# A change to a kernel

A Trainium2 kernel in Tile for eight cores. Each change is traced through the code before it is run; then its result is given, and at the end why.

## The inputs

From the reference program:

~~~python
kernel_name = 'mk_hybrid_d1_jaxref_r8_50ffb7'
~~~

The reference program's inputs, by name, type and shape, before any split over the cores:

~~~text
L0_attn_a_x: bfloat16 [16, 256, 128]
L0_attn_a_Wq: bfloat16 [128, 128]
L0_attn_a_Wk: bfloat16 [128, 128]
L0_attn_a_Wv: bfloat16 [128, 128]
L0_attn_a_Wo: bfloat16 [128, 128]
L0_attn_a_bo: bfloat16 [128]
L0_attn_a_rel_emb: bfloat16 [32, 16]
L0_attn_b_Wq: bfloat16 [128, 1024]
L0_attn_b_Wkv: bfloat16 [128, 2048]
L0_attn_b_Wout: bfloat16 [1024, 128]
L0_attn_b_bout: bfloat16 [128]
L0_ffn_gate_w: bfloat16 [16, 128]
L0_ffn_Wg: bfloat16 [16, 256, 128]
L0_ffn_Wu: bfloat16 [16, 256, 128]
L0_ffn_Wd: bfloat16 [16, 128, 256]
L0_ffn_Ws_g: bfloat16 [256, 128]
L0_ffn_Ws_u: bfloat16 [256, 128]
L0_ffn_Ws_d: bfloat16 [128, 256]
~~~

## The kernel

This version passes the check below. Lines that stand in the diff are not repeated here, as marked.

~~~python
import math
import ml_dtypes
import numpy as np
import concourse.bass as bass
from concourse import mybir
from concourse.ap import AP
F32 = mybir.dt.float32
BF = mybir.dt.bfloat16
FH = mybir.dt.float16
FR = mybir.dt.float32r
U32 = mybir.dt.uint32
ACTF = mybir.ActivationFunctionType
OP = mybir.AluOpType
# ... lines 14 to 19 stand in the diff
def _const_arrays():
    cols = {}
    parts = []
    pos = 0
    def put(name, a):
        nonlocal pos
        full = np.zeros((128, a.shape[1]), np.float32)
        full[: a.shape[0]] = a
        cols[name] = (pos, a.shape[1])
        parts.append(full)
        pos += a.shape[1]
    put("ident", np.eye(128, dtype=np.float32))
    put("rev", np.eye(128, dtype=np.float32)[::-1])
    split = pos
    p = np.arange(128)
    put("triu", (p[:, None] <= p[None, :]).astype(np.float32))
    e = np.arange(16)
    put("wmask", np.tile((e[None, None, :] == 4 * np.arange(4)[None, :, None] + (p // 32)[:, None, None]).reshape(128, 64), (1, 1)).astype(np.float32))
    put("slot", np.tile(np.repeat(np.arange(1, 33, dtype=np.float32), 16)[None, :], (128, 1)))
    pair = (p % 32) // 2
    inv = 1.0 / 10000.0 ** (np.arange(0, 32, 2, dtype=np.float64) / 32)
    ang = np.arange(256)[None, :] * inv[pair][:, None]
    put("cos", np.cos(ang))
    put("sin", np.sin(ang) * np.where(p % 2 == 0, -1.0, 1.0)[:, None])
    n = np.arange(384) - 127
    nn = np.maximum(n, 1).astype(np.float32)
    large = 16 + (np.log(nn / np.float32(16)).astype(np.float32) / np.float32(math.log(8.0)) * np.float32(16)).astype(np.int32)
    bucket = np.where(n < 16, np.maximum(n, 0), np.minimum(large, 31))
    oh = np.zeros((33, 384), np.float32)
    for m in range(384):
        if n[m] >= 0:
            oh[bucket[m], m] = 1.0
# ... lines 52 to 67 stand in the diff
        self.per, self.wk, self.sm, self.ps2, self.ps1 = pools
    def cst(self, name, rows=128):
        o, w = self.cols[name]
        return self.ct[0:rows, o : o + w]
    def setup(self):
        nc, per, ins = self.nc, self.per, self.ins
        arr, self.cols, cut, buck = _const_arrays()
        xb = per.tile([128, 4, 128], BF, name="xb")
        xs = ins["L0_attn_a_x"][:].rearrange("b (s p) d -> p b s d", p=128)
        self.ct = per.tile([128, arr.shape[1]], BF, name="ct")
        tab = nc.inline_tensor(arr, name="cst_tab")
        btab = nc.inline_tensor(buck, name="cst_bucket")
        bk = per.tile([33, 384], BF, name="bk")
        rel = per.tile([33, 16], BF, name="rel")
# ... lines 82 to 100 stand in the diff
        nc.vector.memset(self.onesf[:], 1.0)
        self.va = []
        for b in range(2):
            v = per.tile([128, 2, 16, 18], FH, name=f"va{b}")
            nc.vector.memset(v[:], 1.0)
            self.va.append(v)
        self.wkm = per.tile([128, 4, 128], BF, name="wkm")
        nc.vector.memset(self.wkm[:], 0.0)
        for k in range(4):
            nc.vector.tensor_copy(
                self.wkm[:, k].rearrange("p (g k e) -> p g k e", g=4, k=4)[:, :, k, :],
                wa[:, 1, :].rearrange("p (g k e) -> p g k e", g=4, k=4)[:, :, k, :],
            )
# ... lines 114 to 129 stand in the diff
            nc.sync.dma_start_transpose(out=t[:], in_=src)
            return t
        nc.sync.dma_start(out=self.ct[:, cut:], in_=tab[:, cut:])
        self.gwT = transposed("gwT", ins["L0_ffn_gate_w"][:], 16, 128)
        self.wsg = transposed("wsg", ins["L0_ffn_Ws_g"][:], 256, 128)
        self.wsu = transposed("wsu", ins["L0_ffn_Ws_u"][:], 256, 128)
        self.wg = transposed("wg", ins["L0_ffn_Wg"][:].rearrange("e f d -> (e f) d"), 4096, 128)
        self.wu = transposed("wu", ins["L0_ffn_Wu"][:].rearrange("e f d -> (e f) d"), 4096, 128)
        self.wsd = transposed("wsd", ins["L0_ffn_Ws_d"][:], 128, 256)
        self.wd = transposed("wd", ins["L0_ffn_Wd"][:].rearrange("e d f -> (e d) f"), 2048, 256)
        wq = per.tile([128, 1024], BF, name="wq")
        nc.sync.dma_start(out=wq[:], in_=ins["L0_attn_b_Wq"][:])
        wkv = per.tile([128, 2048], BF, name="wkv")
        nc.sync.dma_start(out=wkv[:], in_=ins["L0_attn_b_Wkv"][:])
        self.wo = per.tile([128, 8, 128], BF, name="wo")
        nc.sync.dma_start(out=self.wo[:], in_=ins["L0_attn_b_Wout"][:].rearrange("(c p) d -> p c d", p=128))
        self.wqk = (wq, wkv)
        self.wv = wkv
    def consts_a(self):
        nc, per = self.nc, self.per
        self.identf = per.tile([128, 128], F32, name="identf")
        nc.vector.tensor_copy(self.identf[:], self.cst("ident"))
    def consts_late(self):
        nc, per = self.nc, self.per
        self.woa = per.tile([128, 128], F32, name="woa")
        nc.gpsimd.tensor_copy(self.woa[:], self.wa[:, 3, :])
# ... lines 156 to 162 stand in the diff
        for i, w in enumerate(self.wqk):
            w4 = w[:, 0:1024].rearrange("p (h v r two) -> p h v r two", h=16, v=2, two=2)
            o = self.wrot[:, i].rearrange("p v (h r two) -> p v h r two", h=16, two=2)
            nc.gpsimd.tensor_copy(o[:, 0], w4[:, :, 0])
            nc.gpsimd.tensor_copy(o[:, 1, :, :, 0], w4[:, :, 0, :, 1])
            nc.gpsimd.tensor_copy(o[:, 1, :, :, 1], w4[:, :, 0, :, 0])
# ... lines 169 to 189 stand in the diff
        for s in range(2):
            self.nc.tensor.transpose(pt[:, s * 128 : s * 128 + 128], in_=xn[:, s, :], identity=self.identf[:])
        return pt[:, 0:256]
    def transpose_to(self, dst, srcs, copy, dtype=BF):
        pt = self.ps1.tile([128, 1024], dtype, name="pj")
        n = len(srcs) * 128
        for i, s in enumerate(srcs):
            self.nc.tensor.transpose(pt[:, i * 128 : i * 128 + 128], in_=s, identity=self.identh[:] if dtype == FH else self.cst("ident"))
        copy(dst, pt[:, 0:n])
    def row_max_neg(self, mx):
        nc = self.nc
        nm = self.sm.tile([128, 2, 16], BF, name="nm")
        nc.vector.tensor_scalar(nm[:], mx[:], scalar1=-1.0, scalar2=None, op0=OP.mult)
        pt = self.ps1.tile([128, 1024], BF, name="pj")
        for qt in range(2):
            nc.tensor.transpose(pt[0:16, qt * 128 : qt * 128 + 128], in_=nm[:, qt, :], identity=self.cst("ident"))
        o = self.wk.tile([128, 256], BF, name="nmT")
        nc.vector.memset(o[:], 0.0)
        nc.vector.tensor_copy(o[0:16, :], pt[0:16, 0:256])
        return o
    def pick(self, h):
# ... lines 211 to 219 stand in the diff
        pt = self.ps1.tile([128, 512], F32, name="pj")
        nc.tensor.matmul(pt[0:1, 0:1], lhsT=bad[:], rhs=self.ones[:, 0:1], start=True, stop=True)
        nc.vector.tensor_copy(flag, pt[0:1, 0:1])
    def attn_a(self, b, safe):
        nc, wk, sm = self.nc, self.wk, self.sm
        x, va = self.x[b], self.va[b]
        xT = self.flip(self.norm(b, F32, mult=8 ** 0.5))
        hi = wk.tile([128, 256], BF, name="hi")
        lo = wk.tile([128, 256], BF, name="lo")
# ... lines 229 to 248 stand in the diff
            mx = sm.tile([128, 2, 16], F32, name="mx")
            for qt in range(2):
                nk = 128 * (qt + 1)
                for k in range(4):
                    for gp in range(2):
                        sc = self.ps2.tile([128, 2, 512], F32, name="sc")
                        for gg in range(2):
                            g = 2 * gp + gg
                            h = 4 * g + k
# ... lines 258 to 264 stand in the diff
        pT = wk.tile([128, 16, 384], FH, name="pTa", tag="pT")
        for k in range(4):
            for gp in range(2):
                sc = self.ps2.tile([128, 2, 512], F32, name="sc")
                h0 = 8 * gp + k
                for gg in range(2):
                    h = h0 + 4 * gg
                    nc.tensor.matmul(sc[:, gg, 0:256], lhsT=rev, rhs=self.tp[:, h, :], start=True, stop=False, skip_group_check=True)
                    nc.tensor.matmul(sc[:, gg, 256:384], lhsT=rev, rhs=self.tp[:, h, 0:128], start=False, stop=False, skip_group_check=True)
# ... lines 274 to 286 stand in the diff
                    for s in range(2):
                        for kk in range(2):
                            nc.tensor.matmul(pv[:, s * 128 : s * 128 + 128], lhsT=hl[kk][:, s * 128 : s * 128 + 128], rhs=self.wa[:, 2, :], start=kk == 0, stop=kk == 1)
# ... lines 290 to 296 stand in the diff
            av = self.ps1.tile([128, 512], F32, name="pj")
            for h in range(16):
                for kt in range(qt + 1):
                    o = qt * 128 if kt == 0 else 256
                    nc.tensor.matmul(av[:, h * 10 : h * 10 + 8], lhsT=pT[:, h, o : o + 128], rhs=va[:, kt, h, 0:8], start=kt == 0, stop=False, skip_group_check=True)
                    nc.tensor.matmul(av[:, h * 10 : h * 10 + 9], lhsT=pT[:, h, o : o + 128], rhs=va[:, kt, h, 8:17], start=False, stop=kt == qt, skip_group_check=True)
# ... lines 303 to 309 stand in the diff
        po = self.ps1.tile([128, 512], F32, name="pj")
        for s in range(2):
# ... lines 312 to 325 stand in the diff
        pas = wk.tile([128, 4, 2, 256], FH, name="pas")
        for t in range(4):
            sc = self.ps2.tile([128, 2, 512], F32, name="sc")
            for i in range(2):
                for v in range(2):
                    nc.tensor.matmul(sc[:, i, v * 256 : v * 256 + 256], lhsT=self.wrot[:, i, v, t * 128 : t * 128 + 128], rhs=xt[:], start=True, stop=True)
# ... lines 332 to 338 stand in the diff
                    for i in range(2):
# ... lines 340 to 346 stand in the diff
            for c in range(2):
                nc.tensor.matmul(sc[:, c, :], lhsT=xt[:, s * 128 : s * 128 + 128], rhs=self.wv[:, 1024 + c * 512 : 1536 + c * 512], start=True, stop=True)
            (nc.scalar.copy if s == 0 else nc.vector.tensor_copy)(vb[:, s, :].rearrange("p (c n) -> p c n", c=2), sc[:])
        nmT = None
        if safe:
            mx = sm.tile([128, 2, 16], F32, name="mx")
            for qt in range(2):
                for hp in range(8):
                    sc = self.ps2.tile([128, 2, 512], F32, name="sc")
                    for hh in range(2):
                        h = 2 * hp + hh
                        t, r = h // 4, 32 * (h % 4)
                        for i, src in enumerate((rot, pas)):
                            nc.tensor.matmul(sc[:, hh, 0:256], lhsT=src[r : r + 32, t, 0, qt * 128 : qt * 128 + 128], rhs=src[r : r + 32, t, 1, :], start=i == 0, stop=i == 1, skip_group_check=True)
                    nc.vector.tensor_reduce(out=mx[:, qt, 2 * hp : 2 * hp + 2], in_=sc[:, :, 0:256], axis=AX.X, op=OP.max)
            nmT = self.row_max_neg(mx)
        pT = wk.tile([128, 16, 512], BF, name="pTb", tag="pT")
        for hp in range(8):
            sc = self.ps2.tile([128, 2, 512], F32, name="sc")
            for kt in range(2):
                for i, src in enumerate((pas, rot)):
                    for hh in range(2):
                        h = 2 * hp + hh
                        t, r = h // 4, 32 * (h % 4)
                        nc.tensor.matmul(sc[:, hh, kt * 256 : kt * 256 + 256], lhsT=src[r : r + 32, t, 1, kt * 128 : kt * 128 + 128], rhs=src[r : r + 32, t, 0, :], start=i == 0, stop=i == 1 and not safe, skip_group_check=True)
                if safe:
                    for hh in range(2):
                        nc.tensor.matmul(sc[:, hh, kt * 256 : kt * 256 + 256], lhsT=self.pick(2 * hp + hh), rhs=nmT[:], start=False, stop=True, skip_group_check=True)
# ... lines 375 to 383 stand in the diff
            for h in range(16):
# ... lines 385 to 390 stand in the diff
                for hh in range(8):
                    h = 8 * c + hh
# ... lines 393 to 442 stand in the diff
        vals = sm.tile([16, 32], F32, name="vals")
        cur = pt[0:16, 0:256]
        for r in range(4):
            v8 = vals[:, 8 * r : 8 * r + 8]
            nc.vector.max(out=v8, in_=cur)
            if r < 3:
# ... lines 449 to 455 stand in the diff
        nc.tensor.matmul(pm[:, 0:16], lhsT=self.onesf[:], rhs=dg[:], start=True, stop=True)
        ms = sm.tile([128, 2, 16], BF, name="ms")
        nc.vector.tensor_tensor(ms[:], pr[:], pm[:, 0:16].unsqueeze(1).to_broadcast([128, 2, 16]), OP.is_ge)
        pp = self.ps1.tile([128, 512], F32, name="pj")
        nc.tensor.matmul(pp[:, 0:16], lhsT=self.cst("triu"), rhs=ms[:, 0, :], start=True, stop=True)
        nc.tensor.matmul(pp[:, 16:32], lhsT=self.ones[:], rhs=ms[:, 0, :], start=True, stop=False)
# ... lines 462 to 478 stand in the diff
            for o, w in ((a, ws[0]), (u, ws[1])):
                for col, lhs, rhs, wd in rhs_of(w):
                    nc.tensor.matmul(o[:, col : col + wd], lhsT=lhs, rhs=rhs, start=True, stop=True)
            gl = wk.tile([128, 512], FH, name="gl")
            nc.scalar.activation(gl[:], a[:], ACTF.Gelu)
            return gl, u
# ... lines 485 to 496 stand in the diff
            for s in range(2):
                nc.tensor.matmul(pw[:, g * 16 : g * 16 + 16], lhsT=oh5[:, s, g], rhs=prh[:, s, :], start=s == 0, stop=s == 1)
        wm = sm.tile([128, 4, 16], F32, name="wm")
        nc.vector.tensor_tensor(wm[:].rearrange("p g e -> p (g e)"), pw[:, 0:64], self.cst("wmask"), OP.mult)
# ... lines 501 to 516 stand in the diff
            for f in range(2):
                nc.tensor.matmul(o, lhsT=hs[:, f * 256 + s * 128 : f * 256 + s * 128 + 128], rhs=self.wsd[:, f, :], start=f == 0, stop=False)
            for g in range(4):
# ... lines 520 to 526 stand in the diff
        tc.tile_pool(name="per", bufs=1) as per,
        tc.tile_pool(name="wk", bufs=2) as wk,
        tc.tile_pool(name="sm", bufs=4) as sm,
        tc.tile_pool(name="ps2", bufs=2, space=PSUM) as ps2,
# ... lines 531 to 568 stand in the diff
~~~

## The check

Each version is built for the chip and then run in the instruction-level simulator with its race detector on. The run must end, and the outputs must be finite and agree with the reference within bounds. A version can fail by a data race, a semaphore race, a deadlock, NaN or inf, wrong values, a read of memory that it has not written, or a refusal by the build. The simulator fills memory that was never written with NaN and refuses most reads of bytes that still belong to an earlier tile. Tile gives a tile its slot at its first write; tiles of one tag take their slots in the order in which the code first writes them, while other ready work may be reordered; a deadlock over slots is found when the kernel is built.

## Change 1, to the kernel above

~~~diff
--- before.py
+++ after.py
@@ -14,6 +14,7 @@
 AX = mybir.AxisListType
 PSUM = bass.MemoryType.PSUM
 NEG = -1.0e30
+LAG = 9.0
 ACTE = mybir.EngineType.Activation
 def input_shard_spec():
     return {"L0_attn_a_x": (("core_a", "core_b", "hbm"), None, None)}
@@ -52,16 +53,17 @@
         else:
             oh[32, m] = NEG
     return np.concatenate(parts, axis=1).astype(ml_dtypes.bfloat16), cols, split, oh.astype(ml_dtypes.bfloat16)
-def drive(*gens):
-    todo = []
+def chain(*gens):
     for g in gens:
-        todo.append([g, 0])
+        yield from g
+def drive(*streams):
+    todo = [[t, n, g] for n, (t, g) in enumerate(streams)]
     while todo:
-        for t in list(todo):
-            try:
-                next(t[0])
-            except StopIteration:
-                todo.remove(t)
+        cur = min(todo, key=lambda e: (e[0], e[1]))
+        try:
+            cur[0] += next(cur[2])
+        except StopIteration:
+            todo.remove(cur)
 class Gen:
     def __init__(self, tc, ins, outs, pools):
         self.tc, self.nc, self.ins, self.outs = tc, tc.nc, ins, outs
@@ -82,19 +84,23 @@
         nc.vector.memset(rel[:], 1.0)
         wa = per.tile([128, 4, 128], BF, name="wa")
         self.wa = wa
+        nc.sync.dma_start(out=bk[:], in_=btab[:])
+        nc.scalar.dma_start(out=rel[0:32, :], in_=ins["L0_attn_a_rel_emb"][:])
         nc.sync.dma_start(out=xb[:, 0:2, :], in_=xs[:, 0])
-        nc.scalar.dma_start(out=rel[0:32, :], in_=ins["L0_attn_a_rel_emb"][:])
-        nc.sync.dma_start(out=bk[:], in_=btab[:])
         nc.scalar.dma_start(out=self.ct[:, 0:cut], in_=tab[:, 0:cut])
         nc.scalar.dma_start(out=wa[:, 1, :], in_=ins["L0_attn_a_Wk"][:])
         nc.scalar.dma_start(out=wa[:, 0, :], in_=ins["L0_attn_a_Wq"][:])
         nc.scalar.dma_start(out=wa[:, 2, :], in_=ins["L0_attn_a_Wv"][:])
-        nc.sync.dma_start(out=xb[:, 2:4, :], in_=xs[:, 1])
         self.xb = xb
         self.x = [per.tile([128, 2, 128], F32, name=f"x{b}") for b in range(2)]
-        self.den = per.tile([128, 136], F32, name="den")
+        self.den = per.tile([128, 134], F32, name="den")
         self.ones = per.tile([128, 128], BF, name="ones")
         nc.vector.memset(self.ones[:], 1.0)
+        self.warm = per.tile([128, 512], BF, name="warm")
+        nc.vector.memset(self.warm[:], 1.0)
+        wp = self.ps1.tile([128, 512], F32, name="pj")
+        for _ in range(10):
+            nc.tensor.matmul(wp[:], lhsT=self.ones[:], rhs=self.warm[:], start=True, stop=True)
         self.mhalf = per.tile([128, 2], F32, name="mhalf")
         nc.vector.memset(self.mhalf[:], -0.5)
         self.onesf = per.tile([16, 128], F32, name="onesf")
@@ -114,16 +120,17 @@
         pt = self.ps1.tile([128, 512], F32, name="pj")
         nc.tensor.matmul(pt[0:16, 0:384], lhsT=rel[:], rhs=bk[:], start=True, stop=True)
         tb = per.tile([16, 384], BF, name="tb")
-        nc.scalar.copy(tb[:], pt[0:16, 0:384])
+        nc.vector.tensor_copy(tb[:], pt[0:16, 0:384])
         scr = nc.dram_tensor("toeplitz", [16, 384], BF)
         nc.sync.dma_start(out=scr[:], in_=tb[:])
         self.tp = per.tile([128, 16, 256], BF, name="tp")
         for k in range(4):
             nc.sync.dma_start(out=self.tp[:, k:16:4, :], in_=AP(scr, 384 * k, [[1, 128], [384 * 4, 4], [1, 256]]))
-        nc.scalar.dma_start(out=wa[:, 3, :], in_=ins["L0_attn_a_Wo"][:])
+        nc.sync.dma_start(out=xb[:, 2:4, :], in_=xs[:, 1])
+        nc.sync.dma_start(out=wa[:, 3, :], in_=ins["L0_attn_a_Wo"][:])
         bias = per.tile([1, 2, 128], BF, name="bias")
-        nc.scalar.dma_start(out=bias[:, 0, :], in_=ins["L0_attn_a_bo"][:].rearrange("(o d) -> o d", o=1))
-        nc.scalar.dma_start(out=bias[:, 1, :], in_=ins["L0_attn_b_bout"][:].rearrange("(o d) -> o d", o=1))
+        nc.sync.dma_start(out=bias[:, 0, :], in_=ins["L0_attn_a_bo"][:].rearrange("(o d) -> o d", o=1))
+        nc.sync.dma_start(out=bias[:, 1, :], in_=ins["L0_attn_b_bout"][:].rearrange("(o d) -> o d", o=1))
         self.bias = bias
         def transposed(name, src, rows, cols):
             t = per.tile([128, cols // 128, rows], BF, name=name)
@@ -156,7 +163,11 @@
         self.identh = per.tile([128, 128], FH, name="identh")
         nc.gpsimd.tensor_copy(self.identh[:], self.cst("ident"))
         self.gwf = per.tile([128, 16], F32, name="gwf")
-        nc.gpsimd.tensor_copy(self.gwf[:], self.gwT[:, 0, :])
+        mean = per.tile([128, 128], BF, name="mean")
+        nc.gpsimd.memset(mean[:], 1.0 / 128)
+        pt = self.ps1.tile([128, 512], F32, name="pj")
+        nc.tensor.matmul(pt[:, 0:16], lhsT=mean[:], rhs=self.gwT[:, 0, :], start=True, stop=True)
+        nc.vector.tensor_tensor(self.gwf[:], self.gwT[:, 0, :], pt[:, 0:16], OP.subtract)
     def rope_weights(self):
         nc, per = self.nc, self.per
         self.wrot = per.tile([128, 2, 3, 512], BF, name="wrot")
@@ -169,21 +180,27 @@
             nc.gpsimd.tensor_copy(o[:, 2], w4[:, :, 1])
     def load_x(self, b):
         self.nc.vector.tensor_copy(self.x[b][:], self.xb[:, 2 * b : 2 * b + 2, :])
-    def norm(self, b, dtype, mult=1.0):
-        nc, wk, sm = self.nc, self.wk, self.sm
+    def stats(self, b, mult=1.0):
+        nc, sm = self.nc, self.sm
         x = self.x[b]
         st = sm.tile([128, 2, 6], F32, name="st")
         mv = sm.tile([128, 2, 2], F32, name="mv")
         for s in range(2):
             nc.vector.bn_stats(out=st[:, s, :], in_=x[:, s, :])
+        for s in range(2):
             nc.vector.bn_aggr(out=mv[:, s, :], in_=st[:, s, :])
         ve = sm.tile([128, 2], F32, name="ve")
         nc.vector.tensor_scalar(ve[:], mv[:, :, 1], scalar1=1e-5, scalar2=mult, op0=OP.add, op1=OP.mult)
         rs = sm.tile([128, 2], F32, name="rs")
         nc.gpsimd.tensor_tensor(rs[:], ve[:], self.mhalf[:], OP.pow)
+        return mv, rs
+    def norm(self, b, dtype, mult=1.0, eng=None, st=None):
+        nc, wk = self.nc, self.wk
+        x = self.x[b]
+        mv, rs = st or self.stats(b, mult)
         xn = wk.tile([128, 2, 128], dtype, name="xn" if dtype == F32 else "xnh")
         for s in range(2):
-            nc.vector.tensor_scalar(xn[:, s, :], x[:, s, :], scalar1=mv[:, s, 0:1], scalar2=rs[:, s : s + 1], op0=OP.subtract, op1=OP.mult)
+            (eng or nc.vector).tensor_scalar(xn[:, s, :], x[:, s, :], scalar1=mv[:, s, 0:1], scalar2=rs[:, s : s + 1], op0=OP.subtract, op1=OP.mult)
         return xn
     def flip(self, xn):
         pt = self.ps1.tile([128, 512], F32, name="pj")
@@ -211,9 +228,9 @@
         return self.cst("ident")[:, h : h + 1].to_broadcast([128, 128])
     def check(self, flag):
         nc, sm = self.nc, self.sm
-        cl = self.wk.tile([128, 136], F32, name="cl", tag="den")
+        cl = self.wk.tile([128, 134], F32, name="cl", tag="den")
         nc.vector.tensor_scalar(cl[:, 0:64], self.den[:, 0:64], scalar1=1e-25, scalar2=1e3, op0=OP.max, op1=OP.min)
-        nc.vector.tensor_scalar(cl[:, 64:136], self.den[:, 64:136], scalar1=1e-25, scalar2=1e25, op0=OP.max, op1=OP.min)
+        nc.vector.tensor_scalar(cl[:, 64:134], self.den[:, 64:134], scalar1=1e-25, scalar2=1e25, op0=OP.max, op1=OP.min)
         nc.vector.tensor_tensor(cl[:], cl[:], self.den[:], OP.not_equal)
         bad = sm.tile([128, 1], BF, name="bad")
         nc.vector.tensor_reduce(out=bad[:], in_=cl[:], axis=AX.X, op=OP.max)
@@ -229,20 +246,21 @@
         nc.scalar.copy(hi[:], xT)
         nc.vector.tensor_tensor(lo[:], xT, hi[:], OP.subtract)
         hl = (hi, lo)
-        yield
+        yield 3.5
         pk = self.ps2.tile([128, 4, 256], F32, name="sc")
         for t in range(4):
             for k in range(2):
                 nc.tensor.matmul(pk[:, t, :], lhsT=self.wkm[:, t, :], rhs=hl[k][:], start=k == 0, stop=k == 1)
-        km = wk.tile([128, 4, 256], F32, name="km")
+        km = wk.tile([128, 4, 256], FR, name="km")
         for half in range(2):
             nc.scalar.copy(km[:, 2 * half : 2 * half + 2], pk[:, 2 * half : 2 * half + 2])
         pq = self.ps1.tile([128, 512], F32, name="pj")
         for k in range(2):
             nc.tensor.matmul(pq[:, 0:256], lhsT=self.wa[:, 0, :], rhs=hl[k][:], start=k == 0, stop=k == 1)
-        qT = wk.tile([128, 256], F32, name="qT")
-        nc.vector.tensor_copy(qT[:], pq[:, 0:256])
-        yield
+        qT = wk.tile([128, 2, 256], FR, name="qT")
+        nc.vector.tensor_copy(qT[:, 0], pq[:, 0:256])
+        nc.vector.tensor_tensor(qT[:, 1], pq[:, 0:256], qT[:, 0], OP.subtract)
+        yield 2.0
         rev = self.cst("rev")
         nmT = None
         if safe:
@@ -258,7 +276,8 @@
                             for kt in range(qt + 1):
                                 o = (qt - kt) * 128
                                 nc.tensor.matmul(sc[:, gg, kt * 128 : kt * 128 + 128], lhsT=self.tp[:, h, o : o + 128], rhs=rev, start=True, stop=False, skip_group_check=True)
-                                nc.tensor.matmul(sc[:, gg, kt * 128 : kt * 128 + 128], lhsT=qT[32 * g : 32 * g + 32, qt * 128 : qt * 128 + 128], rhs=km[32 * g : 32 * g + 32, k, kt * 128 : kt * 128 + 128], start=False, stop=True, skip_group_check=True)
+                                for i in range(2):
+                                    nc.tensor.matmul(sc[:, gg, kt * 128 : kt * 128 + 128], lhsT=qT[32 * g : 32 * g + 32, i, qt * 128 : qt * 128 + 128], rhs=km[32 * g : 32 * g + 32, k, kt * 128 : kt * 128 + 128], start=False, stop=i == 1, skip_group_check=True)
                         h0 = 8 * gp + k
                         nc.vector.tensor_reduce(out=mx[:, qt, h0 : h0 + 5 : 4], in_=sc[:, :, 0:nk], axis=AX.X, op=OP.max)
             nmT = self.row_max_neg(mx)
@@ -274,13 +293,11 @@
                     if safe:
                         nc.tensor.matmul(sc[:, gg, 0:256], lhsT=self.pick(h), rhs=nmT[:], start=False, stop=False, skip_group_check=True)
                         nc.tensor.matmul(sc[:, gg, 256:384], lhsT=self.pick(h), rhs=nmT[:, 128:256], start=False, stop=False, skip_group_check=True)
-                for part in range(2):
+                for kt, i in ((0, 0), (0, 1), (1, 0), (1, 1)):
                     for gg in range(2):
                         r = 32 * (2 * gp + gg)
-                        if part == 0:
-                            nc.tensor.matmul(sc[:, gg, 0:256], lhsT=km[r : r + 32, k, 0:128], rhs=qT[r : r + 32, :], start=False, stop=False, skip_group_check=True)
-                        else:
-                            nc.tensor.matmul(sc[:, gg, 256:384], lhsT=km[r : r + 32, k, 128:256], rhs=qT[r : r + 32, 128:256], start=False, stop=True, skip_group_check=True)
+                        o = sc[:, gg, 0:256] if kt == 0 else sc[:, gg, 256:384]
+                        nc.tensor.matmul(o, lhsT=km[r : r + 32, k, kt * 128 : kt * 128 + 128], rhs=qT[r : r + 32, i, kt * 128 : 256], start=False, stop=kt + i == 2, skip_group_check=True)
                 nc.scalar.activation(pT[:, h0 : h0 + 5 : 4, :], sc[:, :, 0:384], ACTF.Exp)
                 if k == 0 and gp == 0:
                     pv = self.ps1.tile([128, 512], F32, name="pj")
@@ -290,7 +307,7 @@
                     pv4 = pv[:, 0:256].rearrange("p (s h e) -> p s h e", s=2, h=16)
                     nc.scalar.activation(va[:, :, :, 0:8], pv4, ACTF.Copy, scale=8 ** 0.25)
                     nc.vector.scalar_tensor_tensor(out=va[:, :, :, 8:16], in0=pv4, scalar=8 ** 0.25, in1=va[:, :, :, 0:8], op0=OP.mult, op1=OP.subtract)
-                yield
+                yield 0.9
         rl = self.den[:, b * 32 : b * 32 + 32].rearrange("p (q h o) -> p q h o", q=2, o=1)
         at = wk.tile([128, 2, 128], F32, name="at")
         for qt in range(2):
@@ -303,7 +320,7 @@
             av4 = av[:, 0:160].rearrange("p (h e) -> p h e", e=10)
             nc.vector.reciprocal(rl[:, qt], av4[:, :, 8:9])
             nc.vector.tensor_tensor(at[:, qt].rearrange("p (h e) -> p h e", e=8), av4[:, :, 0:8], rl[:, qt].to_broadcast([128, 16, 8]), OP.mult)
-            yield
+            yield 0.9
         aTp = self.flip(at)
         aT = wk.tile([128, 256], F32, name="aT")
         nc.scalar.copy(aT[:], aTp)
@@ -312,14 +329,14 @@
             nc.tensor.matmul(po[:, s * 128 : s * 128 + 128], lhsT=aT[:, s * 128 : s * 128 + 128], rhs=self.woa[:], start=True, stop=False)
             nc.tensor.matmul(po[:, s * 128 : s * 128 + 128], lhsT=self.ones[0:1, :], rhs=self.bias[:, 0, :], start=False, stop=True)
         nc.vector.tensor_tensor(x[:].rearrange("p s d -> p (s d)"), x[:].rearrange("p s d -> p (s d)"), po[:, 0:256], OP.add)
-        yield
-    def attn_b(self, b, safe):
+        yield 1.5
+    def attn_b(self, b, safe, after=None):
         nc, wk, sm = self.nc, self.wk, self.sm
         x = self.x[b]
         xn = self.norm(b, FH)
         xt = wk.tile([128, 256], FH, name="xt")
         self.transpose_to(xt[:], [xn[:, s, :] for s in range(2)], nc.vector.tensor_copy, FH)
-        yield
+        yield 3.0
         o, _ = self.cols["cos"]
         cs = self.ct[:, o : o + 512]
         rot = wk.tile([128, 4, 2, 256], FH, name="rot")
@@ -332,7 +349,7 @@
             tmp = wk.tile([128, 2, 512], FH, name="tmp")
             nc.vector.tensor_tensor(tmp[:], sc[:], cs.unsqueeze(1).to_broadcast([128, 2, 512]), OP.mult)
             nc.gpsimd.tensor_tensor(rot[:, t, :, :], tmp[:, :, 0:256], tmp[:, :, 256:512], OP.add)
-            yield
+            yield 1.2
             if t % 2 == 1:
                 sc = self.ps2.tile([128, 2, 512], F32, name="sc")
                 for tt in range(2):
@@ -340,7 +357,7 @@
                         t2 = t - 1 + tt
                         nc.tensor.matmul(sc[:, tt, i * 256 : i * 256 + 256], lhsT=self.wrot[:, i, 2, t2 * 128 : t2 * 128 + 128], rhs=xt[:], start=True, stop=True)
                 nc.scalar.copy(pas[:, t - 1 : t + 1, :, :].rearrange("p t i q -> p t (i q)"), sc[:])
-                yield
+                yield 0.5
         vb = wk.tile([128, 2, 1024], FH, name="vb")
         def values(s):
             sc = self.ps2.tile([128, 2, 512], F32, name="sc")
@@ -375,9 +392,9 @@
             nc.scalar.activation(pT[:, 2 * hp : 2 * hp + 2, :], sc[:], ACTF.Exp, scale=0.125)
             if hp in (2, 5):
                 values(hp // 3)
-            yield
+            yield 1.0
         att = wk.tile([128, 2, 1024], FH, name="att")
-        aT = wk.tile([128, 2, 8, 128], FH, name="aTb", tag="att")
+        aT = wk.tile([128, 8, 256], FH, name="aTb", tag="att")
         lp = self.ps1.tile([128, 512], F32, name="pj")
         rl = self.den[:, 64 + b * 32 : 96 + b * 32].rearrange("p (q h o) -> p q h o", q=2, o=1)
         for qt in range(2):
@@ -385,6 +402,9 @@
                 for kt in range(2):
                     nc.tensor.matmul(lp[:, qt * 16 + h : qt * 16 + h + 1], lhsT=pT[:, h, kt * 256 + qt * 128 : kt * 256 + qt * 128 + 128], rhs=self.ones[:, 0:1], start=kt == 0, stop=kt == 1, skip_group_check=True)
         nc.vector.reciprocal(rl[:].rearrange("p q h o -> p (q h o)"), lp[:, 0:32])
+        if after:
+            after()
+        yield 1.0
         for qt in range(2):
             for c in range(2):
                 av = self.ps1.tile([128, 512], F32, name="pj")
@@ -393,50 +413,54 @@
                     for kt in range(2):
                         nc.tensor.matmul(av[:, hh * 64 : hh * 64 + 64], lhsT=pT[:, h, kt * 256 + qt * 128 : kt * 256 + qt * 128 + 128], rhs=vb[:, kt, h * 64 : h * 64 + 64], start=kt == 0, stop=kt == 1, skip_group_check=True)
                 nc.vector.tensor_tensor(att[:, qt, c * 512 : c * 512 + 512].rearrange("p (h e) -> p h e", e=64), av[:].rearrange("p (h e) -> p h e", e=64), rl[:, qt, 8 * c : 8 * c + 8, :].to_broadcast([128, 8, 64]), OP.mult)
-                yield
-            self.transpose_to(aT[:, qt, :, :].rearrange("p c q -> p (c q)"), [att[:, qt, c * 128 : c * 128 + 128] for c in range(8)], nc.scalar.copy, FH)
-            yield
-        po = self.ps1.tile([128, 512], F32, name="pj")
-        for s in range(2):
+                yield 0.7
+            self.transpose_to(aT[:, :, qt * 128 : qt * 128 + 128], [att[:, qt, c * 128 : c * 128 + 128] for c in range(8)], nc.scalar.copy, FH)
+            yield 0.5
+        po = self.ps1.tile([128, 2, 128], F32, name="pj")
+        for s in range(2):
+            for h in range(2):
+                nc.tensor.matmul(po[64 * h : 64 * h + 64, s, :], lhsT=self.identf[:, s:128:2], rhs=x[:, h, :], start=True, stop=False, skip_group_check=True, tile_position=(0, 64 * h))
             for c in range(8):
-                nc.tensor.matmul(po[:, s * 128 : s * 128 + 128], lhsT=aT[:, s, c, :], rhs=self.wo[:, c, :], start=c == 0, stop=False)
-            nc.tensor.matmul(po[:, s * 128 : s * 128 + 128], lhsT=self.ones[0:1, :], rhs=self.bias[:, 1, :], start=False, stop=True)
-        nc.vector.tensor_tensor(x[:].rearrange("p s d -> p (s d)"), x[:].rearrange("p s d -> p (s d)"), po[:, 0:256], OP.add)
-        yield
+                nc.tensor.matmul(po[:, s, :], lhsT=aT[:, c, s:256:2], rhs=self.wo[:, c, :], start=False, stop=False, skip_group_check=True)
+            nc.tensor.matmul(po[:, s, :], lhsT=self.ones[0:1, :], rhs=self.bias[:, 1, :], start=False, stop=True, skip_group_check=True)
+        nc.vector.tensor_copy(x[:], po[:])
+        yield 1.5
     def ffn(self, b, n, safe, out=None):
         nc, wk, sm = self.nc, self.wk, self.sm
         x = self.x[b]
-        xf = self.norm(b, F32)
-        xn = wk.tile([128, 2, 128], FH, name="xnh")
-        nc.gpsimd.tensor_copy(xn[:], xf[:])
-        pt = self.flip(xf)
+        pt = self.flip(x)
         xtf = wk.tile([128, 256], F32, name="xtf")
         nc.scalar.copy(xtf[:], pt)
-        xt = wk.tile([128, 256], FH, name="xt")
-        nc.vector.tensor_copy(xt[:], pt)
-        yield
+        mv, rs = self.stats(b)
         pl = self.ps1.tile([128, 512], F32, name="pj")
         for s in range(2):
             nc.tensor.matmul(pl[:, s * 16 : s * 16 + 16], lhsT=xtf[:, s * 128 : s * 128 + 128], rhs=self.gwf[:], start=True, stop=True)
         lg = pl[:, 0:32].rearrange("p (s e) -> p s e", s=2)
+        xn = self.norm(b, FH, st=(mv, rs), eng=nc.gpsimd)
+        yield 2.0
         ex = sm.tile([128, 2, 16], F32, name="ex")
+        if n is None:
+            su = sm.tile([128, 2, 1], F32, name="su")
+        else:
+            k = 128 + 4 * n + 2 * b
+            su = self.den[:, k : k + 2].unsqueeze(2)
         if safe:
             mx = sm.tile([128, 2, 1], F32, name="lmx")
             nc.vector.tensor_reduce(out=mx[:, :, 0], in_=lg, axis=AX.X, op=OP.max)
             nc.vector.tensor_tensor(ex[:], lg, mx[:].to_broadcast([128, 2, 16]), OP.subtract)
-            nc.scalar.activation(ex[:], ex[:], ACTF.Exp)
-        else:
-            nc.scalar.activation(ex[:], lg, ACTF.Exp)
-        k = 128 + 4 * n + 2 * b
-        su = self.den[:, k : k + 2].unsqueeze(2)
-        nc.vector.tensor_reduce(out=su[:, :, 0], in_=ex[:], axis=AX.X, op=OP.add)
+            lg = ex[:]
+        for s in range(2):
+            nc.scalar.activation(ex[:, s], lg[:, s], ACTF.Exp, scale=rs[:, s : s + 1], accum_out=su[:, s])
+        if n is None:
+            tiny = sm.tile([1, 1], F32, name="tiny")
+            nc.scalar.activation(tiny[:], self.identf[0:1, 0:1], ACTF.Gelu)
         rsu = sm.tile([128, 2, 1], F32, name="rsu")
-        nc.vector.reciprocal(rsu[:], su)
+        nc.vector.reciprocal(rsu[:], su[:])
         pr = sm.tile([128, 2, 16], F32, name="pr")
         nc.vector.tensor_tensor(pr[:], ex[:], rsu[:].to_broadcast([128, 2, 16]), OP.mult)
         prh = sm.tile([128, 2, 16], FH, name="prh")
         nc.gpsimd.tensor_copy(prh[:], pr[:])
-        yield
+        yield 1.5
         pt = self.ps1.tile([128, 512], F32, name="pj")
         for s in range(2):
             nc.tensor.transpose(pt[0:16, s * 128 : s * 128 + 128], in_=pr[:, s, :], identity=self.identf[:])
@@ -449,7 +473,7 @@
                 nxt = wk.tile([16, 256], F32, name=f"tk{r}", tag="tk")
                 nc.vector.match_replace(out=nxt[:], in_to_replace=v8, in_values=cur, imm_value=-1.0)
                 cur = nxt[:]
-            yield
+            yield 0.9
         dg = sm.tile([16, 16], F32, name="dg")
         nc.vector.tensor_scalar(dg[:], self.identf[0:16, 0:16], scalar1=vals[:, 31:32], scalar2=None, op0=OP.mult)
         pm = self.ps1.tile([128, 512], F32, name="pj")
@@ -462,17 +486,19 @@
         nc.tensor.matmul(pp[:, 16:32], lhsT=self.cst("triu"), rhs=ms[:, 1, :], start=False, stop=True)
         ps = sm.tile([128, 2, 16], BF, name="ps")
         nc.vector.tensor_tensor(ps[:], pp[:, 0:32].rearrange("p (s e) -> p s e", s=2), ms[:], OP.mult)
-        yield
+        xt = wk.tile([128, 256], FH, name="xt")
+        self.transpose_to(xt[:], [xn[:, s, :] for s in range(2)], nc.scalar.copy, FH)
+        yield 2.0
         oh = wk.tile([128, 2, 16, 32], BF, name="oh")
         sl = self.cst("slot").rearrange("p (c e) -> p c e", e=16)
         for s in range(2):
-            nc.vector.tensor_tensor(oh[:, s].rearrange("p e c -> p c e"), ps[:, s, :].unsqueeze(1).to_broadcast([128, 32, 16]), sl, OP.is_equal)
+            (nc.vector, nc.gpsimd)[s].tensor_tensor(oh[:, s].rearrange("p e c -> p c e"), ps[:, s, :].unsqueeze(1).to_broadcast([128, 32, 16]), sl, OP.is_equal)
         pg = self.ps1.tile([128, 512], F32, name="pj")
         for s in range(2):
             nc.tensor.matmul(pg[:], lhsT=xn[:, s, :], rhs=oh[:, s].rearrange("p e c -> p (e c)"), start=s == 0, stop=s == 1)
         xg = wk.tile([128, 16, 32], FH, name="xg")
         nc.scalar.copy(xg[:].rearrange("p e c -> p (e c)"), pg[:])
-        yield
+        yield 2.0
         def pair(ws, rhs_of, n_e, name):
             a = self.ps1.tile([128, 512], F32, name="pj")
             u = self.ps1.tile([128, 512], F32, name="pj")
@@ -485,12 +511,11 @@
         hs = wk.tile([128, 512], FH, name="hs")
         gl, u = pair((self.wsg, self.wsu), lambda w: [(f * 256, w[:, 0, f * 128 : f * 128 + 128], xt[:], 256) for f in range(2)], 0, "s")
         nc.vector.tensor_tensor(hs[:], gl[:], u[:], OP.mult)
-        yield
         hT = wk.tile([128, 2, 512], FH, name="hT")
         for c in range(2):
             gl, u = pair((self.wg, self.wu), lambda w: [((e % 8) * 64 + f * 32, w[:, 0, e * 256 + f * 128 : e * 256 + f * 128 + 128], xg[:, e, :], 32) for e in range(8 * c, 8 * c + 8) for f in range(2)], 8, "r")
             nc.vector.tensor_tensor(hT[:, c, :], gl[:], u[:], OP.mult)
-            yield
+        yield 4.5
         oh5 = oh[:].rearrange("p s (g j) c -> p s g (j c)", j=4)
         pw = self.ps1.tile([128, 512], F32, name="pj")
         for g in range(4):
@@ -501,16 +526,19 @@
         iw = sm.tile([128, 4], F32, name="iw")
         nc.vector.tensor_reduce(out=iw[:], in_=wm[:], axis=AX.X, op=OP.add)
         ohT = wk.tile([128, 2, 4, 128], BF, name="ohT")
-        self.transpose_to(ohT[:].rearrange("p s g n -> p (s g n)"), [oh5[:, s, g] for s in range(2) for g in range(4)], nc.vector.tensor_copy)
-        pe = self.ps1.tile([128, 4, 128], F32, name="pj")
-        for e in range(16):
-            g, j = e // 4, e % 4
-            for f in range(2):
-                o = (e % 8) * 64 + f * 32
-                nc.tensor.matmul(pe[32 * j : 32 * j + 32, g, :], lhsT=hT[:, e // 8, o : o + 32], rhs=self.wd[:, f, e * 128 : e * 128 + 128], start=f == 0, stop=f == 1, skip_group_check=True, tile_position=(0, 32 * j))
+        self.transpose_to(ohT[:].rearrange("p s g n -> p (s g n)"), [oh5[:, s, g] for s in range(2) for g in range(4)], nc.scalar.copy)
         eo = wk.tile([128, 4, 128], FH, name="eo")
-        nc.vector.tensor_tensor(eo[:], pe[:], iw[:].unsqueeze(2).to_broadcast([128, 4, 128]), OP.mult)
-        yield
+        for c in range(2):
+            pe = self.ps1.tile([128, 2, 128], F32, name="pj")
+            for gi in range(2):
+                g = 2 * c + gi
+                for f in range(2):
+                    for j in range(4):
+                        e = 4 * g + j
+                        o = (e % 8) * 64 + f * 32
+                        nc.tensor.matmul(pe[32 * j : 32 * j + 32, gi, :], lhsT=hT[:, c, o : o + 32], rhs=self.wd[:, f, e * 128 : e * 128 + 128], start=f == 0, stop=f == 1, skip_group_check=True, tile_position=(0, 32 * j))
+            nc.vector.tensor_tensor(eo[:, 2 * c : 2 * c + 2, :], pe[:], iw[:, 2 * c : 2 * c + 2].unsqueeze(2).to_broadcast([128, 2, 128]), OP.mult)
+        yield 2.0
         py = self.ps1.tile([128, 512], F32, name="pj")
         for s in range(2):
             o = py[:, s * 128 : s * 128 + 128]
@@ -520,7 +548,7 @@
                 nc.tensor.matmul(o, lhsT=ohT[:, s, g, :], rhs=eo[:, g, :], start=False, stop=g == 3)
         dst = x[:].rearrange("p s d -> p (s d)") if out is None else out
         nc.vector.tensor_tensor(dst, x[:].rearrange("p s d -> p (s d)"), py[:, 0:256], OP.add)
-        yield
+        yield 1.5
 def kernel(tc, ins, outs):
     nc = tc.nc
     with (
@@ -531,38 +559,42 @@
         tc.tile_pool(name="ps1", bufs=4, space=PSUM) as ps1,
     ):
         g = Gen(tc, ins, outs, (per, wk, sm, ps2, ps1))
-        mine = per.tile([128, 2, 256], BF, name="mine")
-        every = per.tile([128, 8, 512], BF, name="every")
+        mine = [per.tile([128, 256], BF, name=f"mine{b}") for b in range(2)]
+        every = [per.tile([128, 8, 256], BF, name=f"every{b}") for b in range(2)]
         flag = per.tile([1, 1], mybir.dt.int32, name="flag")
-        g.setup()
-        g.consts_a()
-        g.load_x(0)
-        a0 = g.attn_a(0, False)
-        next(a0)
-        g.load_x(1)
-        a1 = g.attn_a(1, False)
-        g.consts_late()
-        drive(a0)
-        drive(a1, g.ffn(0, 0, False))
-        g.rope_weights()
-        drive(g.attn_b(0, False), g.ffn(1, 0, False))
-        drive(g.attn_b(1, False), g.ffn(0, 1, False, mine[:, 0, :]))
-        drive(g.ffn(1, 1, False, mine[:, 1, :]))
-        g.check(flag[:])
+        groups = [list(range(8))]
+        o = outs[0][:].rearrange("(r b) (p s) d -> b p r (s d)", r=8, s=2)
+        def gather(b):
+            with tc.collective(replica_groups=groups, shared_outs=[every[b][:]], sems=1) as cc:
+                (recv,) = cc.sems
+                cc.remote_dma_broadcast_einops(every[b][:], mine[b][:], remote_sem=recv, repeat="R p f -> S p R f")
+                cc.wait_inc(recv, 16, acquire=[every[b][:]])
+            for k in range(2):
+                (nc.sync, nc.scalar)[k].dma_start(out=o[b][:, 4 * k : 4 * k + 4], in_=every[b][:, 4 * k : 4 * k + 4])
+        def first(b):
+            yield from g.attn_a(b, False)
+            yield from g.ffn(b, 0, False)
+            if b == 0:
+                g.rope_weights()
+        def second(b):
+            yield from g.attn_b(b, False, after=(lambda: g.check(flag[:])) if b == 1 else None)
+            if b == 0:
+                yield from g.ffn(0, 1, False, mine[0][:])
+        with tc.manual_schedule(engines={mybir.EngineType.SP, ACTE}):
+            g.setup()
+            g.consts_a()
+            g.load_x(0)
+            g.load_x(1)
+            g.consts_late()
+            drive((0.0, chain(first(0), second(0))), (LAG, chain(first(1), second(1))))
         bad = nc.values_load(flag[:], min_val=0, max_val=128)
         with tc.If(bad != 0):
             for b in range(2):
                 g.load_x(b)
-                drive(g.attn_a(b, True))
-                drive(g.ffn(b, 0, True))
-                drive(g.attn_b(b, True))
-                drive(g.ffn(b, 1, True, mine[:, b, :]))
-        with tc.collective(replica_groups=[list(range(8))], shared_outs=[every[:]], sems=1) as cc:
-            (recv,) = cc.sems
-            cc.remote_dma_broadcast_einops(every[:], mine[:].rearrange("p b n -> p (b n)"), remote_sem=recv, repeat="R p f -> S p R f")
-            cc.wait_inc(recv, 16, acquire=[every[:]])
-        o = outs[0][:].rearrange("(r b) (s p) d -> p r (b s) d", r=8, p=128)
-        e4 = every[:].rearrange("p r (n d) -> p r n d", d=128)
-        for r in range(8):
-            eng = (nc.sync, nc.scalar)[r % 2]
-            eng.dma_start(out=o[:, r], in_=e4[:, r])
+                drive((0.0, g.attn_a(b, True)))
+                drive((0.0, g.ffn(b, 0, True)))
+                drive((0.0, g.attn_b(b, True)))
+            drive((0.0, g.ffn(0, 1, True, mine[0][:])))
+        gather(0)
+        drive((0.0, g.ffn(1, None, True, mine[1][:])))
+        gather(1)
~~~

### Trace

1. Hunks in order.
- `LAG`; `drive` now picks the stream with the least accumulated time; `chain` is new.
- Setup: DMA order changes, `den` shrinks to 134 columns, and `warm` is added with ten matmuls into a `pj` tile.
- `tb` is copied by VectorE; `xb[:, 2:4]`, `wa[:, 3]` and `bias` load on sync.
- `gwf` is centred through a `mean` matmul.
- `stats` is split from `norm`, which gains an engine argument.
- `attn_a`: `km` and `qT` become float32r, with `qT` in two parts.
- `attn_b`: an `after` hook, an `aT` of [128, 8, 256], and a `po` that interleaves tokens and takes in the residual.
- `ffn`: raw-x logits, scaled Exp with `accum_out`, `su`, a later `xt`, split `pe`.
- `kernel`: two streams, `check` inside `attn_b(1)`, two gathers.

2. `den` bounds. `k = 128 + 4 * n + 2 * b`: (n=0,b=0) uses 128..129, (0,1) uses 130..131, and n=1 with b=0 uses 132..133. Batch 1's second call passes `n=None` and uses a tile `su`. 134 columns suffice.

3. Does `check` read 132..133 before they are written? Yields in `attn_a` sum to 3.5+2.0+8×0.9+2×0.9+1.5 = 16.0. In `ffn`: 2.0+1.5+4×0.9+2.0+2.0+4.5+2.0+1.5 = 19.1. In `attn_b` up to the denominator block: 3.0+4×1.2+2×0.5+8×1.0 = 16.8, and in all 16.8+1.0+2×(2×0.7+0.5)+1.5 = 23.1. Stream 1 reaches `after()` at 9+16+19.1+16.8 = 60.9. Stream 0 enters `ffn(0,1)` at 58.2 and resumes for its Exp at 60.2. The smaller key runs first, so the `accum_out` writes are traced before `check`. The margin is 0.7, and the schedule is fixed in Python. Columns 96..127 come from the reciprocal just before the hook.

4. `rope_weights` runs when stream 0 passes 35.1; stream 1 needs `wrot` only at 44.1. All bare yields become numbers, so `cur[0] += next(...)` always gets a float.

5. Slots under overlap. `att` and `aTb` share tag `att` with two slots, so two overlapping `attn_b` tails would want four. Stream 0 first writes `att` at 52.9 and its last reader is traced by 58.2. Stream 1 first writes at 9+16+19.1+17.8 = 61.9, so the tails do not overlap in trace order. `xnh`, `xt`, `rot`, `pas`, `vb`, `pT` and `oh` hold one per stream against two slots. In PSUM, `sc` takes 2×2 banks and `pj` 4, which is all eight. The `pj` tile held across a yield is `pl`, at most one per stream, and `pair` takes two more. Every release precedes the next need in trace order.

6. PSUM groups. `po` is one bank. For s=0, h=0 starts quadrants 0–1 and h=1 starts quadrants 2–3, each with `start=True`; then eight full matmuls and the bias accumulate. For s=1, `start` clears bits over the same bank, but the s=0 columns are complete. The Trainium skill (PSUM) says `first_mm` clears bits, not data, per bank × quadrant, so finished columns survive. In `pe`, for each `gi`, f=0 starts every j quadrant and f=1 follows; the next `gi` begins after that. These are column tiles, each in its own quadrant, and no row tiles conflict.
In `attn_a`, bank `gg` gets rev matmuls and then K=32 matmuls at row `32 * (2 * gp + gg)`; the other `gg` has its own bank. `stop=kt + i == 2` marks the last one.

7. Token permutation. `identf[:, s:128:2]` selects x row 2m+s of half h and places it at partition 64h+m, which is token 128h+2m+s = 2(64h+m)+s. `aT[:, c, s:256:2]` gives column 2p+s. They agree, and the output view `(p s) d -> b p r (s d)` uses the same order. Does routing depend on order? The top-32 threshold is order free; `triu` only numbers slots, and `oh` both gathers and scatters by the same number. The fallback reloads x and goes through the same order, so `ffn(1, None, True)` sees interleaved tokens on either branch.

8. Gate algebra. The `mean` matmul gives each expert's column mean of `gwT`, broadcast to all partitions, so raw x times `gwf` equals (x−μ)·gw. Exp's `scale=rs[:, s:s+1]` supplies the deviation. In the safe case the max is subtracted before a positive scale, which is sound.

9. Operands. GpSimd `tensor_scalar` reads `x`, `mv`, `rs`, all SBUF; the GpSimd one-hot reads `ps` and `ct`, SBUF. `gwf` takes one PSUM input, and `qT[:, 1]` takes one PSUM and one SBUF input. Both operands of the new matmuls are float32r, written by ScalarE or VectorE into that dtype. `qT` has a residual part, `km` does not; the cost is one rounding of k, whose size the Trainium skill does not give.

10. `transpose_to(aT[:, :, qt * 128 : ...])` hands `copy` a [128, 8, 128] output and a `pt[:, 0:n]` input of [128, 1024]. Does that break? Both have 1024 elements per partition in the same order, c then q, so the values land correctly. The Trainium skill describes an operand as a start address with its own step and count pairs, so the two patterns can differ. Whether the builder demands equal shapes is not shown; this stays a residual risk.

11. Warm-up: `ones` and `warm` are memset first; `wp` is never read and is released after its last matmul. `tiny` reads `identf`, written in `consts_a`. Moving DMAs to sync keeps each destination's writer; `load_x(1)` depends on `xb[:, 2:4]`, still loaded in `setup`.

12. Gathers. `mine[b]` and `every[b]` are separate tiles and each collective owns a semaphore waited to 16 with `acquire=[every[b][:]]` before the output DMAs. `mine[0]` is complete, or rewritten in the `If`, before `gather(0)`. Output halves for b=0 and b=1 are disjoint.

13. Forecast: no ordering or value fault follows from the printed lines. The riskiest new access is `check` reading `den[:, 132:134]`, closed by `cur = min(todo, ...)` running 60.2 before 60.9. The remaining doubt is a builder shape rule at `aT` and float32r precision. A pass is expected.

Verdict before the run: it passes the check (chance of passing: 70 in 100).

### Result

The version was refused by the build.

~~~text
AssertionError: tensor_tensor on nc.gpsimd: is_equal with in0 dt.bfloat16, in1 dt.bfloat16 and out dt.bfloat16 has no Pool-engine datapath: with a floating-point out the Pool engine runs only pow, or add, subtract and mult on floating-point inputs (neuron-cc: NCC_IBIR766 "the Pool engine only supports pow/add/subtract/mult for float TensorTensor", or NCC_IXCG966 / NCC_IXCG083 when in0 is a 32- or 64-bit integer); use nc.vector.tensor_tensor
~~~

## Trying a fix

The build refuses `is_equal` in a `tensor_tensor` on `nc.gpsimd` with `in0`, `in1` and `out` all bfloat16: for a `tensor_tensor` with a floating-point output the Pool engine runs only pow, or add, subtract and mult on floating-point inputs. In `ffn`, change 1 turned the one-hot compare into `(nc.vector, nc.gpsimd)[s].tensor_tensor(...)`. At `s == 1` it compares `ps` with the slot constants in `ct` and writes `oh`, all `BF`. Step 9 checked only that these operands lie in SBUF. A repair can issue the compare from an engine that has it; the message names `nc.vector`, which already runs `s == 0`. Subtraction would not give the 0/1 mask that `pg` needs. The other printed Pool `tensor_tensor` calls use `pow` on F32 and `add` on FH, so they stay.

~~~diff
--- before.py
+++ after.py
@@ -493,5 +493,5 @@
         sl = self.cst("slot").rearrange("p (c e) -> p c e", e=16)
         for s in range(2):
-            (nc.vector, nc.gpsimd)[s].tensor_tensor(oh[:, s].rearrange("p e c -> p c e"), ps[:, s, :].unsqueeze(1).to_broadcast([128, 32, 16]), sl, OP.is_equal)
+            nc.vector.tensor_tensor(oh[:, s].rearrange("p e c -> p c e"), ps[:, s, :].unsqueeze(1).to_broadcast([128, 32, 16]), sl, OP.is_equal)
         pg = self.ps1.tile([128, 512], F32, name="pj")
         for s in range(2):
~~~

Both halves of `oh` now come from VectorE, as in the version that passed, so this refusal cannot recur; tiles, slots and operands are unchanged. The risk is a second fault behind it: the build stopped in the first `ffn`, before `attn_b` was traced. There `copy` pairs a [128, 8, 128] output with a [128, 1024] input, and the new float32r matmuls, the interleaved `po` and the two gathers have not been simulated. A pass remains more likely than not. Chance of passing: 66 in 100.

The patched version passed the check.

The pass confirms that the refusal came from this `is_equal` on `nc.gpsimd`. The `aT` copy, the float32r matmuls and the two gathers passed only together with the rest, so no run proves one alone; the patched version was not run on a chip. The patch cures the fault, since VectorE has the operation. It gives up only the split of the one-hot between VectorE and GpSimd.

## Why change 1 failed

The checker's message is the source of the rule: whether Pool can run a `tensor_tensor` depends on the ALU operation together with the dtypes of its inputs and output. Before the change the comparison was issued from `nc.vector` for both values of `s`, so that restriction never applied to it. The restored call leaves the values and addresses of `oh` as they were.

On a chip. The build refuses this version, so no program exists and nothing reaches a chip.

The trace in hindsight. Step 9 went wrong. It visited the line and passed it with "the GpSimd one-hot reads `ps` and `ct`, SBUF". That tests the memory of the operands only; it assumed that an operation legal on VectorE is legal on Pool. The printed code gives the operation and the dtypes, so the line showed what to question, and the checker's rule was needed to answer it.

Step 1 leaves the move of the one-hot out of its list for `ffn`, and the pass expected in step 13 rests on the gap in step 9. Step 4 names a wrong time: 44.1 is where stream 1 enters `attn_b`, and its first matmul on `self.wrot` follows `yield 3.0`, at 47.1. Stream 0 reads `wrot` earlier, at 38.1, which is still after `rope_weights` at 35.1, so the order holds. Step 5's count is of live tiles and holds: `ffn` and `attn_b` both make `xnh` and `xt`, but a stream has at most one of each in use at a time. The lines doubted in steps 9 and 10, the float32r operands and the `aT` copy, are unchanged in the patched version, so neither fails the check.

To carry over. When a change moves a `tensor_tensor` from VectorE to GpSimd, check the ALU operation together with the input and output dtypes against what Pool accepts, besides checking that no operand is in PSUM.
